# A change to a kernel

A Trainium2 kernel in Tile for eight cores. Each change is traced through the code before it is run; then its result is given, and at the end why.

## The inputs

From the reference program:

~~~python
kernel_name = 'mk_decoder_preln_d1_seqx_r4_e0352e'
~~~

The reference program's inputs, by name, type and shape, before any split over the cores:

~~~text
x: bfloat16 [4, 512, 256]
ctx_1024: bfloat16 [4, 1601, 256]
L0_attn_Wq: bfloat16 [256, 1024]
L0_attn_Wk: bfloat16 [256, 1024]
L0_attn_Wv: bfloat16 [256, 1024]
L0_attn_Wo: bfloat16 [1024, 256]
L0_attn_bo: bfloat16 [256]
L0_attn_rel_pos_bias: bfloat16 [16, 256]
L0_xattn_Wq: bfloat16 [256, 256]
L0_xattn_bq: bfloat16 [256]
L0_xattn_Wkv: bfloat16 [512, 256]
L0_xattn_bkv: bfloat16 [512]
L0_xattn_q_gamma: bfloat16 [16]
L0_xattn_k_gamma: bfloat16 [16]
L0_ffn_classifier_weight: bfloat16 [40, 256]
L0_ffn_e_score_correction_bias: bfloat16 [40]
L0_ffn_gate_up_proj: bfloat16 [40, 256, 256]
L0_ffn_down_proj: bfloat16 [32, 256, 128]
~~~

## The kernel

This version passes the check below.

~~~python
from concourse import mybir
import concourse.bass as bass
from contextlib import ExitStack
F = mybir.dt.float32
B = mybir.dt.bfloat16
I32 = mybir.dt.int32
AF = mybir.ActivationFunctionType
OP = mybir.AluOpType
AX = mybir.AxisListType.X
PSUM = bass.MemoryType.PSUM
DRAM = bass.MemoryType.DRAM
RMS_EPS = 1.1920928955078125e-07
def input_shard_spec():
    b = (("core_a", "core_b"), None, None)
    return {"x": b, "ctx_1024": b}
def kernel(tc, ins, outs):
    with ExitStack() as es:
        _body(tc, tc.nc, {k: v[:] for k, v in ins.items()}, outs, es)
def _body(tc, nc, ins, outs, es):
    def pool(name, bufs, stack=es, **k):
        return stack.enter_context(tc.tile_pool(name=name, bufs=bufs, **k))
    cst = pool("cst", 1)
    wk = pool("wk", 1)
    pt = pool("pt", 1)
    psX = {n: pool("ps" + n, 1, space=PSUM) for n in ("xa", "xb", "gA", "gB")}
    psW = pool("psW", 1, space=PSUM)
    psA = pool("psA", 1, space=PSUM)
    drm = pool("drm", 1, space=DRAM)
    early_es = ExitStack()
    ear = pool("ear", 1, stack=early_es)
    V, S, G, T = nc.vector, nc.scalar, nc.gpsimd, nc.tensor
    def ap(t, off, dims):
        a = t[:]
        return bass.AP(a.tensor, a.offset + off, dims)
    x = ins["x"][0]
    xnv = x.rearrange("(c k p) d -> c p k d", p=128, k=2)
    xov = x.rearrange("(c p two) d -> two p c d", p=128, two=2)
    xkt = [ear.tile([128, 2, 256], B, name=f"xkt{c}") for c in range(2)]
    xo = cst.tile([128, 2, 256], B, name="xo")
    rpb = ear.tile([16, 256], B, name="rpb")
    w3 = {n: ear.tile([128, 2, 1024], B, name="w" + n) for n in ("Wk", "Wq", "Wv")}
    ctxT = ear.tile([128, 2, 1664], B, name="ctxT")
    WkvT = ear.tile([128, 2, 512], B, name="WkvT")
    WqxT = cst.tile([128, 2, 256], B, name="WqxT")
    WcT = cst.tile([128, 2, 64], B, name="WcT")
    WcT2 = cst.tile([128, 2, 16], B, name="WcT2")
    WgT = [cst.tile([128, 2, 2048], B, name=f"WgT{i}") for i in range(4)]
    WdT = [cst.tile([128, 1, 2048], B, name=f"WdT{i}") for i in range(4)]
    ctx = ins["ctx_1024"][0]
    TR = nc.sync.dma_start_transpose
    E_ = mybir.EngineType
    es.enter_context(tc.manual_schedule(engines={E_.SP}))
    ms = ExitStack()
    ms.enter_context(tc.manual_schedule())
    S.preload_act_table_set("natural_log_exp_and_others")
    nc.sync.dma_start(out=rpb[:], in_=ins["L0_attn_rel_pos_bias"])
    nc.sync.dma_start(out=xkt[0][:], in_=xnv[0])
    nc.sync.dma_start(out=xkt[1][:], in_=xnv[1])
    def ldw(n):
        nc.sync.dma_start(out=w3[n][:], in_=ins["L0_attn_" + n].rearrange("(c p) n -> p c n", p=128))
    ldw("Wk")
    ldw("Wq")
    warm = cst.tile([128, 512], B, name="warm")
    V.memset(warm[:], 0.0)
    wps = psA.tile([128, 512], F, name="a")
    for _ in range(9):
        T.matmul(wps[:], lhsT=warm[:, 0:128], rhs=warm[:], start=True, stop=True)
    hg = nc.gpsimd.partition_id() % 2
    pm = ear.tile([128, 3, 64], B, name="pm")
    flip = ear.tile([128, 128], B, name="flip")
    ident = cst.tile([128, 128], B, name="ident")
    G.memset(pm[:], 0.0)
    for k, base in enumerate((-126, -127, -126)):
        G.affine_select(out=pm[:, k], in_=pm[:, k], compare_op=OP.not_equal, fill=1.0, base=base, pattern=[[2, 64]], channel_multiplier=1)
    G.tensor_copy(flip[:], pm[:].rearrange("p a b -> p (a b)")[:, bass.ds(hg * 64, 128)])
    def bcast(name, src, n, p=None):
        t = (p or cst).tile([128, n], B, name=name)
        G.dma_start(out=t[:], in_=src.partition_broadcast(128))
        return t
    E = ear.tile([16, 256], B, name="E")
    S.activation(E[:], rpb[:], AF.Exp, scale=1.0 / 64)
    TB0 = ear.tile([16, 384], B, name="TB0")
    TB1 = ear.tile([16, 386], B, name="TB1")
    ps_ = E[:].ap[0][0]
    V.memset(TB0[:, 0:128], 0.0)
    V.memset(TB1[:, 0:129], 0.0)
    V.tensor_copy(TB0[:, 128:256], ap(E, 255, [[ps_, 16], [-2, 128]]))
    V.tensor_copy(TB0[:, 256:384], E[:, 0:1].to_broadcast([16, 128]))
    V.tensor_copy(TB1[:, 129:257], ap(E, 254, [[ps_, 16], [-2, 128]]))
    V.tensor_copy(TB1[:, 257:386], E[:, 0:1].to_broadcast([16, 129]))
    tbl = drm.tile([16, 2, 384], B, name="tbl")
    G.dma_start(out=tbl[:, 0, :], in_=TB0[:])
    G.dma_start(out=tbl[:, 1, :], in_=TB1[:, bass.ds(hg, 384)])
    G.dma_start(out=w3["Wv"][:], in_=ins["L0_attn_Wv"].rearrange("(c p) n -> p c n", p=128))
    EBT = ear.tile([128, 16, 320], B, name="EBT")
    nc.sync.dma_start(out=EBT[0:64], in_=ap(tbl, 1, [[1, 64], [768, 16], [1, 320]]))
    nc.sync.dma_start(out=EBT[64:128], in_=ap(tbl, 384 + 1, [[1, 64], [768, 16], [1, 320]]))
    bkv = cst.tile([128, 512], B, name="bkv")
    G.memset(ident[:], 1.0)
    G.affine_select(out=ident[:], in_=ident[:], compare_op=OP.is_equal, fill=0.0, base=0, pattern=[[-1, 128]], channel_multiplier=1)
    TR(out=WkvT[:], in_=ins["L0_xattn_Wkv"])
    TR(out=ctxT[:, :, 0:512], in_=ctx[0:512, :])
    Wo = ear.tile([128, 8, 256], B, name="Wo")
    nc.sync.dma_start(out=Wo[:], in_=ins["L0_attn_Wo"].rearrange("(c p) n -> p c n", p=128))
    TR(out=ctxT[:, :, 512:1024], in_=ctx[512:1024, :])
    TR(out=WqxT[:], in_=ins["L0_xattn_Wq"])
    TR(out=ctxT[:, :, 1024:1600], in_=ctx[1024:1600, :])
    VV = ear.tile([128, 4, 16, 65], B, name="VV")
    G.memset(VV[:, :, :, 64:65], 1.0)
    kbs = [ear.tile([128, 2, 16, 32], B, name=f"kb{i}") for i in range(3)]
    KxT = cst.tile([128, 13, 4, 128], B, name="KxT")
    Vx = cst.tile([128, 13, 16, 17], B, name="Vx")
    qbs = [cst.tile([128, 16, 32], B, name=f"qb{c}") for c in range(2)]
    bkview = bkv[:].rearrange("p (a two) -> p two a", two=2)
    eps5 = cst.tile([128, 1], F, name="eps5")
    epsr = cst.tile([128, 1], F, name="epsr")
    V.memset(eps5[:], 1e-5)
    V.memset(epsr[:], RMS_EPS)
    okt = cst.tile([128, 34], F, name="okt")
    rsum = cst.tile([128, 2, 16], F, name="rsum")
    okb = cst.tile([128, 2], B, name="okb")
    every_ok = cst.tile([128, 8, 2], B, name="every_ok")
    def ok_inputs():
        G.memset(okt[:, 33:34], 1.0)
        am = cst.tile([128, 33], F, name="am")
        G.tensor_scalar(am[:, 0:16], nm_["gqk"][:], 4.375, None, OP.is_le)
        G.tensor_scalar(am[:, 16:32], nm_["gqk"][:], -4.375, None, OP.is_ge)
        nm_["am"] = am
    def ok_late():
        am = nm_["am"]
        V.tensor_reduce(okt[:, 32:33], am[:, 0:32], axis=AX, op=OP.min)
        V.tensor_reduce(am[0:16, 32:33], rpb[:], axis=AX, op=OP.max, apply_absolute_value=True)
        V.tensor_scalar(okt[0:16, 33:34], am[0:16, 32:33], 1280.0, None, OP.is_le)
    def ok_sums(c):
        o = okt[:, 16 * c:16 * c + 16]
        G.tensor_scalar(o, rsum[:, c], 1e-20, None, OP.is_ge)
        lo = wk.tile([128, 16], F, name="oklo")
        G.tensor_scalar(lo[:], rsum[:, c], 1e20, None, OP.is_le)
        G.tensor_tensor(o, o, lo[:], OP.mult)
    def ok_send():
        with nc.allow_low_precision(reason="zeros and ones"):
            V.tensor_reduce(okb[:, 0:1], okt[:], axis=AX, op=OP.min)
        V.tensor_copy(okb[:, 1:2], okb[:, 0:1])
        with tc.collective(replica_groups=[list(range(8))], shared_outs=[every_ok[:]], sems=1) as cc:
            (recv,) = cc.sems
            cc.remote_dma_broadcast_einops(every_ok[:], okb[:], remote_sem=recv, repeat="R p f -> S p R f")
            cc.wait_inc(recv, 16, acquire=[every_ok[:]])
    okc = cst.tile([128, 1], F, name="okc")
    def ok_min():
        V.tensor_reduce(okc[:], every_ok[:, :, 0], axis=AX, op=OP.min)
    def ok_flag():
        p = big(F, (1, 1), "gB")
        T.matmul(p[:], lhsT=okc[:], rhs=ones1[:], start=True, stop=True)
        flag = cst.tile([1, 1], I32, name="flag")
        V.tensor_scalar(flag[:], p[:], 127.5, None, OP.is_lt)
        return flag
    ones1 = cst.tile([128, 1], F, name="ones1")
    V.memset(ones1[:], 1.0)
    QB = [cst.tile([128, 4, 4, 128], B, name=f"QB{c}") for c in range(2)]
    QP = [cst.tile([128, 4, 128], B, name=f"QP{c}") for c in range(2)]
    nm_ = {}
    xbs = []
    def mems():
        for k in range(3):
            G.memset(kbs[k][:].bitcast(F), 0.0)
        G.dma_start(out=bkv[:], in_=ins["L0_xattn_bkv"].partition_broadcast(128))
        G.dma_start(out=xo[:], in_=xov[bass.ds(hg, 1), :, :, :].rearrange("o p c d -> (o p) c d"))
        bo = nm_["bo"] = bcast("bo", ins["L0_attn_bo"], 256)
        nm_["bqx"] = bcast("bqx", ins["L0_xattn_bq"], 256)
        gq = bcast("gq", ins["L0_xattn_q_gamma"], 16)
        gk = bcast("gk", ins["L0_xattn_k_gamma"], 16)
        for c in range(2):
            G.memset(qbs[c][:].bitcast(F), 0.0)
        for c in range(2):
            G.memset(QB[c][:].bitcast(F), 0.0)
        G.memset(Vx[:, :, :, 16:17], 1.0)
        with nc.allow_non_contiguous_dma(reason="one row"):
            G.dma_start(out=ctxT[:, :, 1600:1601], in_=ctx[1600:1601, :].rearrange("o (c p) -> p c o", p=128))
        nm_["esb"] = bcast("esb", ins["L0_ffn_e_score_correction_bias"], 40)
        for c in range(2):
            xb = cst.tile([128, 256], F, name=f"xb{c}")
            G.tensor_tensor(xb[:], xo[:, c, :], bo[:], OP.add)
            xbs.append(xb)
        gqk = nm_["gqk"] = cst.tile([128, 16], F, name="gqk")
        G.tensor_tensor(gqk[:], gq[:], gk[:], OP.mult)
        G.tensor_scalar(gqk[:], gqk[:], 0.25, None, OP.mult)
        ok_inputs()
    def rsqrt_act(out, var, n, scale, eps, np_=128):
        t = wk.tile([128, n], F, name=f"lnv{n}", bufs=2)
        S.activation(t[0:np_], var, AF.Ln, scale=scale, bias=eps[0:np_])
        S.activation(out, t[0:np_], AF.Exp, scale=-0.5)
    mhalf = cst.tile([128, 1], F, name="mhalf")
    V.memset(mhalf[:], -0.5)
    def rsqrt_pool(out, var, eps):
        t = wk.tile([128, 1], F, name="ve", bufs=2)
        G.tensor_scalar(t[:], var, eps, None, OP.add)
        G.tensor_tensor(out, t[:], mhalf[:], OP.pow)
    def ln_gen(srcs, dsts, act=True):
        n = len(srcs)
        mv = wk.tile([128, n, 2], F, name=f"mv{n}", bufs=2)
        rs = wk.tile([128, n], F, name=f"rs{n}", bufs=2)
        for i, s in enumerate(srcs):
            st = wk.tile([128, 6], F, name="bst", bufs=2)
            V.bn_stats(st[:], s)
            V.bn_aggr(mv[:, i, :], st[:])
        yield
        if act:
            rsqrt_act(rs[:], mv[:, :, 1], n, 1.0, eps5)
        else:
            rsqrt_pool(rs[:], mv[:, 0, 1:2], 1e-5)
        for i, (s, d) in enumerate(zip(srcs, dsts)):
            V.tensor_scalar(d, s, mv[:, i, 0:1], rs[:, i:i + 1], OP.subtract, OP.mult)
    def ln(srcs, dsts, act=True):
        for _ in ln_gen(srcs, dsts, act):
            pass
    xT = ear.tile([128, 2, 512], B, name="xT")
    KT = ear.tile([128, 8, 512], B, name="KT")
    QT = ear.tile([128, 8, 256], B, name="QT")
    x1 = [cst.tile([128, 256], F, name=f"x1_{c}") for c in range(2)]
    x2 = [cst.tile([128, 256], F, name=f"x2_{c}") for c in range(2)]
    xps = xT[:].ap[0][0]
    ebs = EBT[:].ap[0][0]
    rot = [0]
    def big(dtype=F, shape=(128, 1024), tag=None):
        if tag is None:
            tag = ("xa", "xb")[rot[0] % 2]
            rot[0] += 1
        if tag == "w":
            return psW.tile(list(shape), dtype, name="w")
        return psX[tag].tile(list(shape), dtype, name="s" + tag)
    grot = [0]
    def gtag():
        grot[0] += 1
        return ("gA", "gB")[grot[0] % 2]
    def ev2(dst, src):
        n = dst.shape[1] // 2
        V.tensor_copy(dst[:, 0:n], src[:, 0:n])
        S.copy(dst[:, n:], src[:, n:])
    def lnT(c):
        xn = [wk.tile([128, 256], B, name=f"xn{i}") for i in range(2)]
        ln([xkt[c][:, i, :] for i in range(2)], [t[:] for t in xn])
        p = psA.tile([128, 2, 256], B, name="a")
        for d in range(2):
            for i in range(2):
                T.transpose(p[:, d, i * 128:(i + 1) * 128], xn[i][:, d * 128:(d + 1) * 128], flip[:])
        V.tensor_copy(xT[:, :, c * 256:(c + 1) * 256], p[:])
    def kproj(c, j0, n, tag, cp):
        p = big(F, (128, n, 256), tag)
        for j in range(n):
            for d in range(2):
                T.matmul(p[:, j, :], lhsT=w3["Wk"][:, d, (j0 + j) * 128:(j0 + j + 1) * 128], rhs=xT[:, d, c * 256:(c + 1) * 256], start=d == 0, stop=d == 1)
        cp(KT[:, j0:j0 + n, c * 256:(c + 1) * 256], p[:])
    def qproj(c, j0, n, tag, cp):
        p = big(F, (128, n, 128), tag)
        for j in range(n):
            for d in range(2):
                rhs = ap(xT, d * 512 + c * 256 + 63, [[xps, 128], [128, 2], [-1, 64]])
                T.matmul(p[:, j, :], lhsT=w3["Wq"][:, d, (j0 + j) * 128:(j0 + j + 1) * 128], rhs=rhs, start=d == 0, stop=d == 1)
        cp(QT[:, j0:j0 + n, c * 128:(c + 1) * 128], p[:])
    def vproj(kt, j0, n, tag, cp):
        p = big(F, (128, n, 512), tag)
        for j in range(n):
            for d in range(2):
                T.matmul(p[:, j, :], lhsT=xT[:, d, kt * 128:(kt + 1) * 128], rhs=w3["Wv"][:, d, (j0 + j) * 512:(j0 + j + 1) * 512], start=d == 0, stop=d == 1)
        cp(VV[:, kt, 8 * j0:8 * (j0 + n), 0:64], p[:].rearrange("p t (a b) -> p (t a) b", b=64))
    def selfattn(c):
        nk = 2 * c + 2
        ppu = 2 // (c + 1)
        O = wk.tile([128, 16, 64], B, name="O", bufs=2)
        box = [None]
        def spv(u, P2):
            for j in range(ppu):
                for b in range(2):
                    hd = 2 * (u * ppu + j) + b
                    if c == 1 and hd % 4 == 0:
                        box[0] = psW.tile([128, 4, 65], F, name="w")
                    if c == 0 and hd % 4 == 0:
                        box[0] = (psA if c == 0 and hd % 8 == 4 else psW).tile([128, 4, 65], F, name="a" if c == 0 and hd % 8 == 4 else "w")
                    acc = box[0]
                    na = 4
                    for kr in range(nk):
                        T.matmul(acc[:, hd % na, :], lhsT=P2[:, b, j, kr, :], rhs=VV[:, nk - 1 - kr, hd, :], start=(hd % na == 0 and kr == 0), stop=(kr == nk - 1), skip_group_check=True)
                    if hd % na == na - 1:
                        r = rsum[:, c, hd - na + 1:hd + 1]
                        V.reciprocal(r, acc[:, :, 64])
                        V.tensor_tensor(O[:, hd - na + 1:hd + 1, :], acc[:, :, 0:64], r.unsqueeze(2).to_broadcast([128, na, 64]), OP.mult)
        P2s = {}
        def S_(u):
            if c == 0:
                s0 = big(F, (128, 2, ppu, nk, 128))
                sv = [s0[:, 0], s0[:, 1]]
            else:
                tt = [big(F, (128, ppu, nk, 128), t) for t in ("gA", "gB")]
                sv = [t[:] for t in tt]
            for j in range(ppu):
                hp = u * ppu + j
                for kr in range(nk):
                    kt = nk - 1 - kr
                    for b in range(2):
                        T.matmul(sv[b][:, j, kr, :], lhsT=KT[64 * b:64 * b + 64, hp, kt * 128:(kt + 1) * 128], rhs=QT[64 * b:64 * b + 64, hp, c * 128:(c + 1) * 128], start=True, stop=True)
            def later():
                P = pt.tile([128, 2, ppu, nk, 128], B, name="P", bufs=5)
                P2 = pt.tile([128, 2, ppu, nk, 128], B, name="P2", bufs=5)
                if c == 0:
                    S.activation(P[:], s0[:], AF.Exp, scale=1.0 / 64)
                for b in range(2):
                    if c:
                        S.activation(P[:, b], sv[b], AF.Exp, scale=1.0 / 64)
                    h0 = 2 * u * ppu + b
                    eb = ap(EBT, h0 * 320, [[ebs, 128], [640, ppu], [64, nk], [1, 128]])
                    V.tensor_tensor(P2[:, b], P[:, b], eb, OP.mult)
                P2s[u] = P2
            return later
        def PV_(u):
            spv(u, P2s.pop(u))
        def OT_():
            OT = wk.tile([128, 8, 128], B, name="OT")
            of = O[:].rearrange("p a b -> p (a b)")
            p = psW.tile([128, 8, 128], B, name="w")
            for i in range(8):
                T.transpose(p[:, i, :], of[:, i * 128:(i + 1) * 128], ident[:])
            V.tensor_copy(OT[:], p[:])
            box[0] = OT
        yb = [None]
        def Wo_(i0=0, i1=8):
            if i0 == 0:
                yb[0] = psW.tile([128, 256], F, name="w")
            y = yb[0]
            for i in range(i0, i1):
                T.matmul(y[:], lhsT=box[0][:, i, :], rhs=Wo[:, i, :], start=i == 0, stop=i == 7)
            if i1 < 8:
                return
            V.tensor_tensor(x1[c][:], y[:], xbs[c][:], OP.add)
            ok_sums(c)
        return S_, PV_, OT_, Wo_
    def ctxkv(k0, act, tags):
        n = 2 if k0 < 12 else 1
        m = 128 if k0 < 12 else 65
        kn = wk.tile([128, 2, 256], B, name="kn", bufs=3)
        sq = wk.tile([128, 2, 256], B, name="sq", bufs=2)
        ss = wk.tile([128, 32], F, name="ss", bufs=2)
        rr = wk.tile([128, 32], F, name="rr", bufs=2)
        def part(i):
            kt = k0 + i
            p = big(F, (128, 512), tags[i])
            for d in range(2):
                T.matmul(p[0:m, :], lhsT=ctxT[:, d, kt * 128:kt * 128 + m], rhs=WkvT[:, d, :], start=d == 0, stop=d == 1)
            pv = p[0:m].rearrange("p (a two) -> p two a", two=2)
            V.tensor_tensor(kn[0:m, i], pv[:, 0], bkview[0:m, 0], OP.add)
            (S.copy if act else V.tensor_copy)(Vx[0:m, kt, :, 0:16], pv[:, 1].rearrange("p (a b) -> p a b", b=16))
            if i < n - 1:
                return None
            if act:
                S.activation(sq[0:m, 0:n], kn[0:m, 0:n], AF.Square)
            else:
                G.tensor_tensor(sq[0:m, 0:n], kn[0:m, 0:n], kn[0:m, 0:n], OP.mult)
            V.tensor_reduce(ss[0:m, 0:n * 16], sq[0:m, 0:n].rearrange("p n (a b) -> p (n a) b", b=16), axis=AX, op=OP.add)
            kb = kbs[k0 // 2 % 3]
            def later():
                rsqrt_act(rr[0:m, 0:n * 16], ss[0:m, 0:n * 16], n * 16, 1.0 / 16, epsr, m)
                G.tensor_tensor(kb[0:m, 0:n, :, 0:16].rearrange("p n a b -> p (n a) b"), kn[0:m, 0:n].rearrange("p n (a b) -> p (n a) b", b=16), rr[0:m, 0:n * 16].unsqueeze(2).to_broadcast([m, n * 16, 16]), OP.mult)
                TR(out=KxT[:, k0:k0 + n].rearrange("p k g b -> p (k g) b"), in_=kb[:, 0:n].rearrange("p k a b -> p (k a b)"))
            return later
        return part
    def ctxnow(k0):
        f = ctxkv(k0, True, (gtag(), gtag()))
        f(0)
        f(1)()
    def qprep(c):
        xn = wk.tile([128, 256], B, name="xnq", bufs=2)
        yield from ln_gen([x1[c][:]], [xn[:]])
        yield
        p = psW.tile([128, 2, 128], B, name="w")
        for d in range(2):
            T.transpose(p[:, d, :], xn[:, d * 128:(d + 1) * 128], ident[:])
        xnT = wk.tile([128, 2, 128], B, name="xnT", bufs=2)
        V.tensor_copy(xnT[:], p[:])
        yield
        pq = psW.tile([128, 256], F, name="w")
        for d in range(2):
            T.matmul(pq[:], lhsT=xnT[:, d, :], rhs=WqxT[:, d, :], start=d == 0, stop=d == 1)
        q = wk.tile([128, 16, 16], F, name="q")
        V.tensor_tensor(q[:].rearrange("p a b -> p (a b)"), pq[:], nm_["bqx"][:], OP.add)
        sq = wk.tile([128, 16, 16], F, name="qsq")
        V.tensor_tensor(sq[:], q[:], q[:], OP.mult)
        ss = wk.tile([128, 16], F, name="qss")
        V.tensor_reduce(ss[:], sq[:], axis=AX, op=OP.add)
        rr = wk.tile([128, 16], F, name="qrr")
        qg = wk.tile([128, 16, 16], F, name="qg")
        G.tensor_tensor(qg[:], q[:], nm_["gqk"][:].unsqueeze(1).to_broadcast([128, 16, 16]), OP.mult)
        yield
        rsqrt_act(rr[:], ss[:], 16, 1.0 / 16, epsr)
        V.tensor_tensor(qbs[c][:, :, 0:16], qg[:], rr[:].unsqueeze(2).to_broadcast([128, 16, 16]), OP.mult)
        yield
        qbf = qbs[c][:].rearrange("p a b -> p (a b)")
        pT = psW.tile([128, 4, 128], B, name="w")
        for d in range(4):
            T.transpose(pT[:, d, :], qbf[:, d * 128:(d + 1) * 128], ident[:])
        V.tensor_copy(QP[c][:], pT[:])
        for j in range(4):
            (V if c else G).tensor_copy(QB[c][32 * j:32 * j + 32, :, j, :], QP[c][32 * j:32 * j + 32])
        G.tensor_tensor(x1[c][:], x1[c][:], bkview[:, 1], OP.add)
        yield
    units = [(q, g) for q in range(3) for g in range(4)] + [(3, 0)]
    def scores(c, quad, g, hs, tiled=False):
        m = 65 if quad == 3 else 128
        ts = [big(F, (128, 2, 4, 128), ("xa", "xb")[h]) for h in hs]
        if tiled:
            for i in range(4):
                for h, t, j in [(h, t, j) for h, t in zip(hs, ts) for j in (2 * h, 2 * h + 1)]:
                    kt, gg = (12, i) if quad == 3 else (4 * quad + i, g)
                    T.matmul(t[0:m, j % 2, i, :], lhsT=KxT[32 * j:32 * j + 32, kt, gg, 0:m], rhs=QP[c][32 * j:32 * j + 32, gg, :], start=True, stop=True)
        else:
            for h, t in zip(hs, ts):
                for i in range(2):
                    kt, gg = (12, 2 * h + i) if quad == 3 else (4 * quad + 2 * h + i, g)
                    T.matmul(t[0:m, i], lhsT=KxT[:, kt, gg, 0:m], rhs=QB[c][:, gg], start=True, stop=True)
        return ts
    accs = [None, None]
    def pv(c, quad, g, h, P, tiled=False):
        m = 65 if quad == 3 else 128
        first = accs[c] is None
        if first:
            accs[c] = psA.tile([128, 16, 17], F, name="a")
        for a in range(2):
            for b in range(4):
                i, j = (b, 2 * h + a) if tiled else (2 * h + a, b)
                kt, gg = (12, i) if quad == 3 else (4 * quad + i, g)
                T.matmul(accs[c][:, 4 * gg + j, :], lhsT=P[0:m, a, b, :], rhs=Vx[0:m, kt, 4 * gg + j, :], start=first, stop=kt == (11 if c else 12), skip_group_check=True)
                first = False
    def xfinish(c, h0=0, h1=16):
        acc = accs[c]
        n = h1 - h0
        r = wk.tile([128, 16], F, name="r16")
        V.reciprocal(r[:, 0:n], acc[:, h0:h1, 16])
        o = wk.tile([128, 16, 16], F, name="ox")
        V.tensor_tensor(o[:, 0:n], acc[:, h0:h1, 0:16], r[:, 0:n].unsqueeze(2).to_broadcast([128, n, 16]), OP.mult)
        V.tensor_tensor(x2[c][:, 16 * h0:16 * h1], o[:, 0:n].rearrange("p a b -> p (a b)"), x1[c][:, 16 * h0:16 * h1], OP.add)
        if c == 1:
            for k in range(h0 // 4, h1 // 4):
                V.bn_stats(st4[:, k, :], x2[1][:, 64 * k:64 * k + 64])
    st4 = cst.tile([128, 4, 6], F, name="st4")
    def xloop(steps, wide, half):
        o1 = units[0:8] + units[12:13] + units[8:12]
        order = [(0, q, g) for q, g in units] + [(1, q, g) for q, g in o1]
        t = scores(*order[0], (0, 1), True)
        tl = True
        due = {}
        pend = None
        for n, (c, q, g) in enumerate(order):
            m = 65 if q == 3 else 128
            nt, ntl = [], n in wide or n in half
            for k in range(2):
                h = 2 * n + k
                P = pt.tile([128, 2, 4, 128], B, name="P", bufs=5)
                S.activation(P[0:m], t[k][0:m], AF.Exp)
                for f in due.pop(h, ()):
                    f()
                if n + 1 < len(order):
                    if n not in wide:
                        nt += scores(*order[n + 1], (k,), ntl)
                    elif k == 1:
                        nt += scores(*order[n + 1], (0, 1), True)
                if pend is not None:
                    pv(*pend)
                pend = (c, q, g, k, P, tl)
                if n in (12, 25) and k == 1:
                    pv(*pend)
                    pend = None
                    if c == 0:
                        xfinish(0)
                    else:
                        xfinish(1, 12, 16)
                if n == 25 and k == 0:
                    xfinish(1, 0, 12)
                for f in steps.get(h, ()):
                    r = f()
                    if r is not None:
                        due.setdefault(h + r[0], []).append(r[1])
            t, tl = nt, ntl
        for h in sorted(due):
            for f in due[h]:
                f()
    late = {}
    def router(c):
        st = late[c]
        xn, xnT = st["xn"], st["xnT"]
        pl = psW.tile([128, 40], F, name="w")
        for d in range(2):
            T.matmul(pl[:], lhsT=xnT[:, d, :], rhs=WcT[:, d, 0:40], start=d == 0, stop=d == 1)
        yield
        nm = wk.tile([128, 1], F, name="nm")
        V.tensor_reduce(nm[:], pl[:], axis=AX, op=OP.max, negate=True)
        yield
        e = wk.tile([128, 40], F, name="e")
        sm = wk.tile([128, 1], F, name="sm")
        S.activation(e[:], pl[:], AF.Exp, bias=nm[:], accum_out=sm[:])
        r1 = wk.tile([128, 1], F, name="r1")
        V.reciprocal(r1[:], sm[:])
        sel = wk.tile([128, 40], F, name="sel")
        V.scalar_tensor_tensor(sel[:], e[:], r1[:], nm_["esb"][:], op0=OP.mult, op1=OP.add)
        m8 = wk.tile([128, 8], F, name="m8")
        V.max(m8[:], sel[:])
        w = wk.tile([128, 40], F, name="w")
        V.scalar_tensor_tensor(w[:], sel[:], m8[:, 5:6], e[:], op0=OP.is_ge, op1=OP.mult)
        wb = st["wb"]
        V.tensor_scalar(wb[:, 0:32], w[:, 0:32], r1[:], 2.5 if c else 1.25, OP.mult, OP.mult)
        yield
        pw = psW.tile([128, 128], B, name="w")
        T.transpose(pw[:], wb[:], ident[:])
        wT = wk.tile([32, 128], B, name="wT")
        V.tensor_copy(wT[:], pw[0:32])
        wd = drm.tile([32, 128], B, name=f"wd{c}")
        nc.sync.dma_start(out=wd[:], in_=wT[:])
        wbc = st["wbc"]
        for i in range(4):
            nc.sync.dma_start(out=wbc[:, 8 * i:8 * i + 8, :], in_=wd[8 * i:8 * i + 8, :].rearrange("a b -> (a b)").partition_broadcast(128))
        zs = wk.tile([128, 1], F, name="zs")
        V.tensor_reduce(zs[:], w[:, 32:40], axis=AX, op=OP.add)
        V.tensor_scalar(zs[:], zs[:], r1[:], 2.5, OP.mult, OP.mult)
        V.scalar_tensor_tensor(st["xz"][:], xn[:], zs[:], x2[c][:], op0=OP.mult, op1=OP.add)
        yield
    def moe_front(c):
        st = late[c]
        xn, xnT = st["xn"], st["xnT"]
        if c == 0:
            ln([x2[c][:]], [xn[:]], act=False)
        else:
            mv = wk.tile([128, 2], F, name="mvl")
            rs = wk.tile([128, 1], F, name="rsl")
            V.bn_aggr(mv[:], st4[:])
            rsqrt_pool(rs[:], mv[:, 1:2], 1e-5)
            V.tensor_scalar(xn[:], x2[c][:], mv[:, 0:1], rs[:], OP.subtract, OP.mult)
        yield
        p = psW.tile([128, 2, 128], B, name="w")
        for d in range(2):
            T.transpose(p[:, d, :], xn[:, d * 128:(d + 1) * 128], ident[:])
        V.tensor_copy(xnT[:], p[:])
        yield
    def moe_gu(c, e0, n, tag):
        st = late[c]
        xnT, t2a = st["xnT"], st["t2"]
        gu_ = big(F, (128, 2, n, 128), tag)
        if c == 0 and e0 % 4 == 0:
            T.matmul(gu_[:], lhsT=warm[:, 0:128], rhs=warm[:], start=True, stop=True)
        for j in range(n):
            ex = e0 + j
            wt = WgT[ex // 8]
            for k in range(2):
                for d in range(2):
                    o0 = (ex % 8) * 256 + k * 128
                    T.matmul(gu_[:, k, j, :], lhsT=wt[:, d, o0:o0 + 128], rhs=xnT[:, d, :], start=d == 0, stop=d == 1, skip_group_check=True)
        def later():
            th = wk.tile([128, n, 128], B, name=f"th{n}", bufs=2)
            t2v = t2a[:, e0:e0 + n, :]
            if c:
                S.activation(th[:], gu_[:, 0], AF.Silu)
                u = gu_[:, 1]
                if n == 4 and e0 < 24:
                    ub = wk.tile([128, n, 128], B, name=f"ub{n}", bufs=2)
                    S.copy(ub[:], gu_[:, 1])
                    u = ub[:]
                V.tensor_tensor(t2v, th[:], u, OP.mult)
                return
            t1 = wk.tile([128, n, 128], B, name=f"t1{n}", bufs=2)
            S.activation(th[:], gu_[:, 0], AF.Tanh, scale=0.5)
            V.scalar_tensor_tensor(t1[:], th[:], 1.0, gu_[:, 0], op0=OP.add, op1=OP.mult)
            V.tensor_tensor(t2v, t1[:], gu_[:, 1], OP.mult)
        return later
    def moe_t3(c, g):
        st = late[c]
        V.tensor_tensor(st["t2"][:, 8 * g:8 * g + 8, :], st["t2"][:, 8 * g:8 * g + 8, :], st["wbc"][:, 8 * g:8 * g + 8, :], OP.mult)
    def moe_y(c, g):
        st = late[c]
        if g == 0:
            st["y"] = psA.tile([128, 256], F, name="a") if c else big(F, (128, 256), "gA")
        y = st["y"]
        for j in range(8):
            ex = 8 * g + j
            T.matmul(y[:], lhsT=st["t2"][:, ex, :], rhs=WdT[g][:, 0, j * 256:(j + 1) * 256], start=ex == 0, stop=ex == 31)
    def moe_fin(c):
        V.tensor_tensor(late[c]["fin"][:], late[c]["y"][:], late[c]["xz"][:], OP.add)
    def gather(c):
        ev = late[c]["every"]
        with tc.collective(replica_groups=[list(range(8))], shared_outs=[ev[:]], sems=1) as cc:
            (recv,) = cc.sems
            cc.remote_dma_broadcast_einops(ev[:], late[c]["fin"][:], remote_sem=recv, repeat="R p f -> S p R f")
            cc.wait_inc(recv, 16, acquire=[ev[:]])
    def put(c):
        oap = outs[0][:]
        dst = bass.AP(oap.tensor, oap.offset + c * 128 * 512, [[512, 128], [131072, 4], [1, 512]])
        nc.sync.dma_start(out=dst, in_=late[c]["every"][:].rearrange("p (b t) d -> p b (t d)", t=2))
    def run(gen, n=None):
        k = 0
        for _ in gen:
            k += 1
            if n is not None and k >= n:
                return False
        return True
    def chain(*gs):
        for g in gs:
            yield from g
    def drive(main, bg, per):
        for _ in main:
            for _ in range(per):
                next(bg, None)
    lnT(0)
    ms.close()
    mems()
    kproj(0, 0, 4, "xa", ev2)
    kproj(0, 4, 4, "xb", ev2)
    qproj(0, 0, 4, "gA", V.tensor_copy)
    qproj(0, 4, 4, "gB", S.copy)
    lnT(1)
    S_, PV_, OT_, Wo_ = selfattn(0)
    S_(0)()
    S_(1)()
    vproj(0, 0, 1, "gA", V.tensor_copy)
    vproj(0, 1, 1, "gB", S.copy)
    vproj(1, 0, 1, "gA", V.tensor_copy)
    vproj(1, 1, 1, "gB", S.copy)
    PV_(0)
    S_(2)()
    PV_(1)
    S_(3)()
    PV_(2)
    PV_(3)
    OT_()
    Wo_()
    run(qprep(0))
    ctxnow(0)
    ctxnow(2)
    for k in range(4):
        kproj(1, 2 * k, 2, gtag(), S.copy)
    qproj(1, 0, 4, gtag(), S.copy)
    qproj(1, 4, 4, gtag(), S.copy)
    ctxnow(4)
    for k in range(4):
        vproj(2 + k // 2, k % 2, 1, gtag(), V.tensor_copy if k % 2 else S.copy)
    ctxnow(6)
    S1, PV1, OT1, Wo1 = selfattn(1)
    es.enter_context(tc.manual_schedule())
    def moeload():
        gu = ins["L0_ffn_gate_up_proj"]
        dn = ins["L0_ffn_down_proj"]
        TR(out=WcT[:, :, 0:32], in_=ins["L0_ffn_classifier_weight"][0:32, :])
        TR(out=WcT2[:], in_=ins["L0_ffn_classifier_weight"][24:40, :])
        for i in range(4):
            TR(out=WgT[i][:], in_=gu[8 * i:8 * i + 8].rearrange("e i h -> (e i) h"))
        for i in range(4):
            TR(out=WdT[i][:], in_=dn[8 * i:8 * i + 8].rearrange("e h i -> (e h) i"))
        G.tensor_copy(WcT[:, :, 32:40], WcT2[:, :, 8:16])
    steps = {}
    def at(h, *fs):
        steps.setdefault(h, []).extend(fs)
    def adv(g, tag=None):
        return lambda: (next(g, None), tag)[1]
    qp1 = qprep(1)
    def s1(u):
        return (1, S1(u))
    def kvp(f, i):
        r = f(i)
        return None if r is None else (4, r)
    c8, c10, c12 = ctxkv(8, False, ("w", "w")), ctxkv(10, False, ("w", "w")), ctxkv(12, False, ("gA",))
    for k in range(4):
        at(k, lambda k=k: kvp((c8, c10)[k // 2], k % 2))
    for k in range(8):
        at(k, lambda k=k: s1(k))
        at((4, 5, 6, 7, 8, 8, 9, 9)[k], lambda k=k: PV1(k))
    at(8, lambda: kvp(c12, 0))
    at(15, moeload)
    at(11, OT1)
    at(12, lambda: Wo1(0, 4))
    at(13, lambda: Wo1(4, 8))
    for h in (13, 16, 17, 18, 21, 23):
        at(h, adv(qp1))
    def heat(k):
        p = big(F, (128, 512), "gA")
        for _ in range(k):
            T.matmul(p[:], lhsT=warm[:, 0:128], rhs=warm[:], start=True, stop=True)
    for h in (23, 24, 25, 26):
        at(h, lambda: heat(1))
    def openlate():
        early_es.close()
        openlat("lat", lat_es)
    lat_es = ExitStack()
    def openlat(pn, stack):
        lat = pool(pn, 1, stack=stack, reuse_waits="tile")
        for c in range(2):
            late[c] = dict(
                xn=lat.tile([128, 256], B, name=f"lxn{c}"), xnT=lat.tile([128, 2, 128], B, name=f"lxnT{c}"),
                t2=lat.tile([128, 32, 128], B, name=f"lt2{c}"), wbc=lat.tile([128, 32, 128], B, name=f"lwbc{c}"),
                wb=lat.tile([128, 128], B, name=f"lwb{c}"), xz=lat.tile([128, 256], F, name=f"lxz{c}"),
                fin=lat.tile([128, 256], B, name=f"lfin{c}"), every=lat.tile([128, 8, 256], B, name=f"lev{c}"))
            G.memset(late[c]["wb"][:], 0.0)
    at(25, openlate)
    g0 = {}
    def open0():
        g0.update(f=moe_front(0), r=router(0))
    at(26, open0)
    nx = lambda k: (lambda: (next(g0[k], None), None)[1])
    at(27, nx("f"))
    at(29, nx("f"))
    at(30, nx("r"))
    at(31, nx("r"))
    tags = ["gA", "gB"] * 3 + ["w", "gA", "gB"] * 4
    for k in range(16):
        at(31 + k // 2 * 2, lambda k=k: (2, moe_gu(0, 2 * k, 2, tags[k])))
    at(25, lambda: S.preload_act_table_set("exp_and_others") and None)
    at(33, nx("r"))
    at(35, nx("r"))
    for g in range(4):
        at(42 + 2 * g, lambda g=g: moe_t3(0, g))
    at(14, ok_late)
    at(41, ok_send)
    at(48, ok_min)
    at(50, lambda: moe_y(0, 0))
    xloop(steps, {0, 12} | set(range(16, 24)), {4, 5, 6})
    fr, ro = moe_front(1), router(1)
    next(fr)
    for g in range(1, 4):
        moe_y(0, g)
    next(fr)
    flag = ok_flag()
    next(ro)
    moe_fin(0)
    gather(0)
    plan = [("xa", 4), ("xb", 4), ("gA", 2), ("gB", 2)] * 2 + [("xa", 4), ("xb", 4)]
    pend, e0 = [], 0
    for k, (tag, n) in enumerate(plan):
        pend.append(moe_gu(1, e0, n, tag))
        e0 += n
        if k in (0, 1):
            next(ro)
        if k == 1:
            run(ro)
            put(0)
        if k >= 2:
            pend.pop(0)()
    for g in range(2):
        moe_t3(1, g)
        moe_y(1, g)
    for f in pend:
        f()
    for g in range(2, 4):
        moe_t3(1, g)
        moe_y(1, g)
    moe_fin(1)
    gather(1)
    put(1)
    def slow_attn(st):
        se = pool("slow", 1, stack=st)
        xk = se.tile([128, 4, 256], B, name="xk")
        nc.sync.dma_start(out=xk[:], in_=x.rearrange("(t p) d -> p t d", p=128))
        ws = {}
        for n in ("Wq", "Wk", "Wv"):
            ws[n] = se.tile([128, 2, 1024], B, name="s" + n)
            nc.sync.dma_start(out=ws[n][:], in_=ins["L0_attn_" + n].rearrange("(c p) n -> p c n", p=128))
        wo = se.tile([128, 8, 256], B, name="sWo")
        nc.sync.dma_start(out=wo[:], in_=ins["L0_attn_Wo"].rearrange("(c p) n -> p c n", p=128))
        rb = se.tile([16, 256], B, name="rb")
        nc.sync.dma_start(out=rb[:], in_=ins["L0_attn_rel_pos_bias"])
        ta = se.tile([16, 1026], B, name="ta")
        V.memset(ta[:, 0:513], -3e38)
        V.tensor_copy(ta[:, 513:769], ap(rb, 255, [[rb[:].ap[0][0], 16], [-1, 256]]))
        V.tensor_copy(ta[:, 769:1026], rb[:, 0:1].to_broadcast([16, 257]))
        tb = se.tile([16, 1024], B, name="tb")
        G.tensor_copy(tb[:], ta[:, bass.ds(nc.gpsimd.partition_id() % 2 + 1, 1024)])
        td = drm.tile([16, 1024], B, name="td")
        nc.sync.dma_start(out=td[:], in_=tb[:])
        xkn = se.tile([128, 4, 256], B, name="xkn")
        xon = se.tile([128, 2, 256], B, name="xon")
        for i in range(2):
            ln([xk[:, 2 * i + t, :] for t in range(2)], [xkn[:, 2 * i + t, :] for t in range(2)])
        ln([xo[:, t, :] for t in range(2)], [xon[:, t, :] for t in range(2)])
        xkT = se.tile([128, 2, 512], B, name="xkT")
        xoT = se.tile([128, 2, 256], B, name="xoT")
        for src, dst, n in ((xkn, xkT, 4), (xon, xoT, 2)):
            p = psA.tile([128, 2, n * 128], B, name="a")
            for d in range(2):
                for t in range(n):
                    T.transpose(p[:, d, t * 128:(t + 1) * 128], src[:, t, d * 128:(d + 1) * 128], ident[:])
            w = n * 128
            if n == 4:
                dst = bass.AP(dst[:].tensor, dst[:].offset + w - 1, [dst[:].ap[0], [w, 2], [-1, w]])
            else:
                dst = dst[:]
            V.tensor_copy(dst, p[:])
        k_, q_, v_ = (se.tile([128, a, b], B, name=n) for a, b, n in ((8, 512, "sk"), (8, 256, "sq"), (4, 1024, "sv")))
        for i in range(8):
            for wn, rhs, dst in (("Wk", xkT, k_[:, i, :]), ("Wq", xoT, q_[:, i, :])):
                p = big(F, (128, dst.shape[1]), gtag())
                for d in range(2):
                    T.matmul(p[:], lhsT=ws[wn][:, d, i * 128:(i + 1) * 128], rhs=rhs[:, d, :], start=d == 0, stop=d == 1)
                V.tensor_copy(dst, p[:])
            t, b = i // 2, i % 2
            p = big(F, (128, 512), gtag())
            for d in range(2):
                T.matmul(p[:], lhsT=xkT[:, d, t * 128:(t + 1) * 128], rhs=ws["Wv"][:, d, b * 512:(b + 1) * 512], start=d == 0, stop=d == 1)
            S.copy(v_[:, t, b * 512:(b + 1) * 512], p[:])
        so = se.tile([128, 16, 64], B, name="so")
        bia = se.tile([128, 512], B, name="bia")
        sb = se.tile([128, 512], F, name="sb")
        ex = se.tile([128, 512], B, name="ex")
        exT = se.tile([128, 4, 128], B, name="exT")
        nm = se.tile([128, 1], F, name="snm")
        mm = se.tile([128, 2], F, name="smm")
        sm = se.tile([128, 1], F, name="ssm")
        ot = se.tile([128, 8, 128], B, name="sot")
        xe = se.tile([128, 1601], B, name="xe")
        xeT = se.tile([128, 13, 128], B, name="xeT")
        ox = se.tile([128, 16, 16], F, name="sox")
        for c in range(2):
            for h in range(16):
                nc.sync.dma_start(out=bia[:], in_=ap(td, h * 1024 + 1 + 256 * c, [[2, 128], [1, 512]]))
                b = 64 * (h % 2)
                p = big(F, (128, 512), gtag())
                T.matmul(p[:], lhsT=q_[b:b + 64, h // 2, c * 128:(c + 1) * 128], rhs=k_[b:b + 64, h // 2, :], start=True, stop=True)
                V.tensor_tensor(sb[:], p[:], bia[:], OP.add)
                V.tensor_reduce(nm[:], sb[:], axis=AX, op=OP.max, negate=True)
                V.tensor_scalar(nm[:], nm[:], 1.0 / 64, None, OP.mult)
                S.activation(ex[:], sb[:], AF.Exp, scale=1.0 / 64, bias=nm[:], accum_out=sm[:])
                V.reciprocal(sm[:], sm[:])
                pT = psW.tile([128, 4, 128], B, name="w")
                for t in range(4):
                    T.transpose(pT[:, t, :], ex[:, t * 128:(t + 1) * 128], ident[:])
                V.tensor_copy(exT[:], pT[:])
                po = psA.tile([128, 64], F, name="a")
                for t in range(4):
                    T.matmul(po[:], lhsT=exT[:, t, :], rhs=v_[:, t, h * 64:(h + 1) * 64], start=t == 0, stop=t == 3)
                V.tensor_scalar(so[:, h, :], po[:], sm[:], None, OP.mult)
            of = so[:].rearrange("p a b -> p (a b)")
            pT = psW.tile([128, 8, 128], B, name="w")
            for t in range(8):
                T.transpose(pT[:, t, :], of[:, t * 128:(t + 1) * 128], ident[:])
            V.tensor_copy(ot[:], pT[:])
            y = psW.tile([128, 256], F, name="w")
            for t in range(8):
                T.matmul(y[:], lhsT=ot[:, t, :], rhs=wo[:, t, :], start=t == 0, stop=t == 7)
            V.tensor_tensor(x1[c][:], y[:], xbs[c][:], OP.add)
            run(qprep(c))
            for h in range(16):
                g, j = h // 4, h % 4
                pp = [big(F, (128, 8, 128), t) for t in ("xa", "xb")]
                for kt in range(13):
                    m = 128 if kt < 12 else 65
                    T.matmul(pp[kt // 8][:, kt % 8, 0:m], lhsT=QP[c][32 * j:32 * j + 32, g, :], rhs=KxT[32 * j:32 * j + 32, kt, g, 0:m], start=True, stop=True)
                pf = [t[:].rearrange("p a b -> p (a b)") for t in pp]
                V.tensor_reduce(mm[:, 0:1], pf[0], axis=AX, op=OP.max)
                V.tensor_reduce(mm[:, 1:2], pf[1][:, 0:577], axis=AX, op=OP.max)
                V.tensor_reduce(nm[:], mm[:], axis=AX, op=OP.max, negate=True)
                S.activation(xe[:, 0:1024], pf[0], AF.Exp, bias=nm[:])
                S.activation(xe[:, 1024:1601], pf[1][:, 0:577], AF.Exp, bias=nm[:])
                for k0, n in ((0, 8), (8, 5)):
                    pT = psW.tile([128, 8, 128], B, name="w")
                    for i in range(n):
                        m = 128 if k0 + i < 12 else 65
                        T.transpose(pT[0:m, i, :], xe[:, (k0 + i) * 128:(k0 + i) * 128 + m], ident[:])
                    nf = min(n, 12 - k0)
                    V.tensor_copy(xeT[:, k0:k0 + nf], pT[:, 0:nf])
                    if nf < n:
                        V.tensor_copy(xeT[0:65, 12], pT[0:65, nf])
                po = psA.tile([128, 17], F, name="a")
                for kt in range(13):
                    m = 128 if kt < 12 else 65
                    T.matmul(po[:], lhsT=xeT[0:m, kt, :], rhs=Vx[0:m, kt, h, :], start=kt == 0, stop=kt == 12)
                V.reciprocal(sm[:], po[:, 16:17])
                V.tensor_scalar(ox[:, h, :], po[:, 0:16], sm[:], None, OP.mult)
            V.tensor_tensor(x2[c][:], ox[:].rearrange("p a b -> p (a b)"), x1[c][:], OP.add)
            if c == 1:
                for k in range(4):
                    V.bn_stats(st4[:, k, :], x2[1][:, 64 * k:64 * k + 64])
    def slow_moe(st):
        openlat("lats", st)
        for c in range(2):
            run(moe_front(c))
            run(router(c))
            for e in range(0, 32, 2):
                moe_gu(c, e, 2, gtag())()
            for g in range(4):
                moe_t3(c, g)
                moe_y(c, g)
            moe_fin(c)
            gather(c)
            put(c)
    fl = nc.values_load(flag[0:1, 0:1], min_val=0, max_val=1, skip_runtime_bounds_check_because="result of a comparison")
    lat_es.close()
    with tc.If(fl > 0, preferred_fallthrough_block=False):
        for f in (slow_attn, slow_moe):
            with ExitStack() as st:
                f(st)
~~~

## The check

Each version is built for the chip and then run in the instruction-level simulator with its race detector on. The run must end, and the outputs must be finite and agree with the reference within bounds. A version can fail by a data race, a semaphore race, a deadlock, NaN or inf, wrong values, a read of memory that it has not written, or a refusal by the build. The simulator fills memory that was never written with NaN and refuses most reads of bytes that still belong to an earlier tile. Tile gives a tile its slot at its first write; tiles of one tag take their slots in the order in which the code first writes them, while other ready work may be reordered; a deadlock over slots is found when the kernel is built.

## Change 1, to the kernel above

~~~diff
--- before.py
+++ after.py
@@ -700,12 +700,12 @@
     at(26, open0)
     nx = lambda k: (lambda: (next(g0[k], None), None)[1])
     at(27, nx("f"))
-    at(29, nx("f"))
+    at(28, nx("f"))
     at(30, nx("r"))
     at(31, nx("r"))
     tags = ["gA", "gB"] * 3 + ["w", "gA", "gB"] * 4
     for k in range(16):
-        at(31 + k // 2 * 2, lambda k=k: (2, moe_gu(0, 2 * k, 2, tags[k])))
+        at(29 + k // 2 * 2, lambda k=k: (2, moe_gu(0, 2 * k, 2, tags[k])))
     at(25, lambda: S.preload_act_table_set("exp_and_others") and None)
     at(33, nx("r"))
     at(35, nx("r"))
~~~

### Trace

1. Hunk, line by line. `at(28, nx("f"))` moves the second step of `moe_front(0)` from half-step 29 to 28: a `psW` tile (tag "w"), two PE transposes, and the copy into `lxnT0`. `at(29 + k // 2 * 2, ...)` moves all sixteen `moe_gu(0, 2k, 2, tags[k])` calls two half-steps earlier. They use tags gA, gB and "w" (one slot each), read `xnT` and `WgT`, and their `later` falls due two half-steps after the call.

2. The front at 28. `xn` is written by `ln` at 27 and read by the transposes at 28. Before it, tag "w" last served `qprep(1)`, whose six advances fall at 13, 16, 17, 18, 21 and 23; the sixth writes `pT` and copies it into `QP[1]` within that same step. The next "w" tile after 28 is the router's `pl` at 30, and the front's `p` is already emptied by `V.tensor_copy(xnT[:], p[:])` at 28. The first `moe_gu` at 29 reads `xnT` after that copy. This move leaves every reader behind its writer.

3. First trips of the experts. k=0 (gA) and k=1 (gB) come at 29, due at 31. In `xloop`, `for f in due.pop(h, ())` runs before `for f in steps.get(h, ())`, so at 31 the readers of k=0 and 1 are emitted before k=2 and 3 write gA and gB. The `heat` tiles in gA end at 26 and have no reader. Does gA or gB ever get rewritten ahead of its readers? k=2,3 at 31, due 33; k=4,5 at 33, due 35: each pair is emptied before the next is written.

4. Tag "w" is also used by experts: `tags = ["gA", "gB"] * 3 + ["w", "gA", "gB"] * 4`, so `tags[6]` is "w". k=6 now goes to 29 + 6 = 35 and its `later` to 37. The router shares this tag: `pl` is written at 30, read at 31 by `nm`, and read last at 33 by `S.activation(e[:], pl[:], AF.Exp, ...)`. The next advance, `at(35, nx("r"))`, makes `pw = psW.tile([128, 128], B, name="w")`, transposes into it and copies it into `wT`.

5. Which comes first at 35? The `for k in range(16)` loop registers its steps before `at(35, nx("r"))`, and `at` extends a list. The list at 35 is therefore: gu k=6, gu k=7, router. So the first writes on tag "w" run: `pl`, the k=6 `gu_`, then `pw`. The k=6 tile begins with the warm matmul, since e0 = 12 and 12 % 4 == 0, so it holds the slot from there.

6. Can the k=6 tile be released before `pw` is written? `psW` has `bufs` 1. The readers of `gu_` are in `later` at 37: a Tanh on ACT, `V.scalar_tensor_tensor(t1[:], ..., gu_[:, 0], ...)` and `V.tensor_tensor(t2v, t1[:], gu_[:, 1], ...)`. ACT can reach its part: the scores for n=18 were emitted at half-step 35 before the steps, because n=17 is in `wide`. DVE cannot: the router step at 35 places `V.tensor_copy(wT[:], pw[0:32])` before them, and that copy needs the transpose into `pw`.

7. The cycle is then: the `pw` transpose on PE waits for the k=6 slot; the slot waits for the two DVE reads at 37; these stand behind the `wT` copy on DVE; the copy waits for the `pw` transpose. Could the scheduler lift the DVE reads over the copy? `es.enter_context(tc.manual_schedule())` is entered before `xloop`, so the engines keep the written order; the Trainium skill also gives the VectorE queue as strict FIFO. Nothing opens the cycle.

8. Was the old placement free of it? k=6 stood at 37, after `pw` had been written and copied at 35, while 35 held k=4 and 5 on gA and gB. The shift of two half-steps alone creates the meeting.

9. Remaining places. k=9 ("w") at 37 follows the due work of k=6; k=12 at 41 and k=15 at 43 follow their predecessors' readers at 39 and 43. `moe_t3(0, 0)` at 42 needs k=3's `t2`, due at 33. `moe_y(0, 0)` takes gA at 50; its last expert user, k=13 at 41, is read at 43. These orders hold.

10. Weighing: the only fault is the single "w" slot at half-step 35, and it does not depend on timing. The build should meet the slot cycle while placing `pw`, before any simulated value exists. The forecast is a deadlock.

Verdict before the run: it deadlocks (chance of passing: 4 in 100).

### Result

The version deadlocked.

~~~text
concourse.bass_interp.DeadlockException: Deadlock detected!
Tile w_1772 (needed by I-1773, InstMatmult from kernel.py::510) is waiting for a slot of tag 'w' (without tag= or offset=, a tile's tag is its name) of pool 'psW' (bufs=1); all of that tag's slots are held by w_1753.
If the tiles on a line above must be live at the same time, raise bufs= for their tag or give some of them another tag.
Core 0, ins I-1775, InstTensorCopy from kernel.py::512 deadlocked waiting for instruction I-1773, InstMatmult from kernel.py::510 to complete in instruction I-1775
Core 0, ins I-1777, InstDMACopy from kernel.py::514 deadlocked waiting for instruction I-1775, InstTensorCopy from kernel.py::512 to complete in instruction I-1777
Core 0, ins I-1778, InstDMACopy from kernel.py::517 deadlocked waiting for instruction I-1777, InstDMACopy from kernel.py::514 to complete in instruction I-1778
Core 0, ins I-1779, InstDMACopy from kernel.py::517 deadlocked waiting for instruction I-1777, InstDMACopy from kernel.py::514 to complete in instruction I-1779
Core 0, ins I-1779, InstDMACopy from kernel.py::517 deadlocked waiting for instruction I-1778, InstDMACopy from kernel.py::517 to start in instruction I-1779
Core 0, ins I-1780, InstDMACopy from kernel.py::517 deadlocked waiting for instruction I-1779, InstDMACopy from kernel.py::517 to start in instruction I-1780
Core 0, ins I-1783, InstTensorReduce from kernel.py::519 deadlocked waiting for instruction I-1775, Inst
~~~

## Trying a fix

Steps 5 to 7 found it: w_1772 is `pw`, whose transpose is I-1773; w_1753, the holder, is the k=6 `gu_`; I-1775 is the `wT` copy. One repair is to empty `pw` before k=6 writes, so the router step is registered ahead of the expert loop.

~~~diff
--- before.py
+++ after.py
@@ -704,4 +704,5 @@
     at(30, nx("r"))
     at(31, nx("r"))
+    at(35, nx("r"))
     tags = ["gA", "gB"] * 3 + ["w", "gA", "gB"] * 4
     for k in range(16):
@@ -709,5 +710,4 @@
     at(25, lambda: S.preload_act_table_set("exp_and_others") and None)
     at(33, nx("r"))
-    at(35, nx("r"))
     for g in range(4):
         at(42 + 2 * g, lambda g=g: moe_t3(0, g))
~~~

At 35 tag "w" is now written by `pw`, emptied by the `wT` copy, and only then written by k=6, whose readers at 37 precede k=9. `pl` is last read at 33. Tags gA and gB keep step 3's pattern, and both half-step shifts stay. No tile, bank or semaphore is added. The remaining risk is a later fault that the build stopped short of showing, such as an ordering over the reused early memory. Chance of passing: 93 in 100.

The patched version passed the check.

The run confirms that transposing into `pw` and copying it out before the k=6 call breaks the slot cycle, and that both moves of change 1 pass together; the patched version was not run on a chip. The patch removes the cycle itself: k=6's first matmul now waits for the `wT` copy, which waits for nothing of k=6, and k=7 stands behind it on the tensor engine. Giving k=6 a later half-step is another place to mend; it was not run, and k=9's write on the same tag at 37 would then have to be checked against k=6's later readers.

## Why change 1 failed

The rule, from the code and the message: with `bufs` 1, no reader of a tile may stand, in its engine's fixed order, behind work that waits for the next tile's first write. Before the change the k=6 call stood at 31 + 6 = 37, after `pw` had been written at 35 and copied out within that same step.

On a chip. The build stops while the instructions are being ordered, so no program exists and nothing reaches a chip.

The trace in hindsight. Steps 5 to 7 decided it, and they hold: the registration order at 35, the reads due at 37, and the copy into `wT` between them.

The claim in step 7 that `manual_schedule` keeps the written order rests on its use in the code, not on a printed definition; the message fits it. The failing build stopped before any value existed. The patched version keeps `at(28, nx("f"))` and all sixteen expert calls at their earlier half-steps, so its pass bears out the orders in steps 2, 3 and 9 together. Only the order within half-step 35 differs.

To carry over. When a step that takes a one-slot tag is moved in a hand-ordered schedule, list all first writes and last reads of that tag by half-step, including the order of registration within one half-step. Where another tile of the tag is first written between a tile's write and its deferred reader, check that nothing the reader needs, and nothing ahead of it in its engine's order, waits directly or through other engines for that write.
